# A change to a kernel

A Trainium2 kernel in raw Bass. Each change is traced through the code before it is run; then its result is given, and at the end why.

## The inputs

The reference program's inputs, by name, type and shape:

~~~text
L0_attn_hidden_states: float32 [8, 256, 256]
L0_attn_Wi: float32 [256, 256]
L0_attn_Wf: float32 [256, 256]
L0_attn_Wg: float32 [256, 256]
L0_attn_g_norm_weight: float32 [256]
L0_attn_Wo: float32 [256, 256]
L0_ffn_gate_w: float32 [8, 256]
L0_ffn_router_bias: float32 [8]
L0_ffn_W1: float32 [8, 256, 176]
L0_ffn_W3: float32 [8, 256, 176]
L0_ffn_W2: float32 [8, 176, 256]
L0_ffn_sw1: float32 [352, 256]
L0_ffn_sw3: float32 [352, 256]
L0_ffn_sw2: float32 [256, 352]
L1_attn_Wq: float32 [256, 256]
L1_attn_bq: float32 [256]
L1_attn_Wk: float32 [256, 256]
L1_attn_bk: float32 [256]
L1_attn_Wv: float32 [256, 256]
L1_attn_bv: float32 [256]
L1_attn_Wo: float32 [256, 256]
L1_attn_bo: float32 [256]
L1_ffn_gate_w: float32 [256, 16]
L1_ffn_expert_bias: float32 [16]
L1_ffn_shared_gate_w: float32 [256, 128]
L1_ffn_shared_up_w: float32 [256, 128]
L1_ffn_shared_down_w: float32 [128, 256]
L1_ffn_experts_gate_up: float32 [16, 256, 256]
L1_ffn_experts_down: float32 [16, 128, 256]
~~~

## The kernel

This version passes the check below. Parts that the changes do not touch are left out, as marked.

~~~python
import numpy as np
import concourse.bass as bass
from concourse import mybir
from contextlib import ExitStack
F32 = mybir.dt.float32
F16 = mybir.dt.float16
I32 = mybir.dt.int32
ALU = mybir.AluOpType
ACT = mybir.ActivationFunctionType
AX = mybir.AxisListType
P = 128
HALF = P // 2
D = 256
KD = D // P
# ... lines 15 to 19 left out
B, S = 8, 256
BT = S // P
T = B * S
NTT = T // P
GT = 4
NG = NTT // GT
GW = GT * P
# ... lines 27 to 29 left out
SCORE_SCALE = 0.5
# ... lines 31 to 50 left out
Q = 32
def macaron_kernel(nc, a, out):
    ctx = ExitStack()
    with ctx:
# ... lines 55 to 59 left out
        XT = sb("XT", [P, KD, T])
        XN = sb("XN", [P, NTT, ROW])
        Y2 = sb("Y2", [P, NTT, D])
        ident = sb("ident", [P, P])
        ones = sb("ones", [P, P])
# ... lines 65 to 75 left out
        epsc = sb("epsc", [P, 1])
# ... lines 77 to 80 left out
        for n, m in (("f0", MOE0), ("f1", MOE1)):
            w2 = w2_at[:, :].rearrange("p (k e d) -> p k e d", k=len(m.KH), e=m.E)
            LAYERS[n] = dict(
                m=m,
                router=sb(n + "_router", [P, KD, Q]),
                bias=sb(n + "_bias", [P, m.E]),
                w13=w13_at[:, 0:KD * m.E * 2 * m.H].rearrange("p (k e h) -> p k e h", k=KD, e=m.E),
                w2=[w2[0:kp, k] for k, kp in enumerate(m.KH)],
# ... lines 89 to 92 left out
        hw = {n: sb("h_" + n, [P, KD, D]) for n in ("wf", "wi", "wg", "wo")}
        hnorm = sb("h_norm", [P, KD])
# ... lines 95 to 99 left out
        st = sb("st", [P, NTT, 6])
        mv = sb("mv", [P, NTT, 2])
        sd = sb("sd", [P, NTT])
        rs = sb("rs", [P, NTT])
        shift = sb("shift", [P, NTT])
        wts = sb("wts", [P, 2, NTT])
        slots = sb("slots", [P, 2, NTT], I32)
# ... lines 107 to 129 left out
        f_score = c(NTT * MAXE)
        f_sel = c(GT * MAXE)
        f_tmp = c(GT * MAXE)
        f_all = c(NTT * MAXE)
        f_oh = [c(NTT * MAXE), c(NTT * MAXE)]
# ... lines 135 to 137 left out
        f_top = c(2, NTT)
        f_sum = c(NTT)
        f_slotf = c(2, NTT)
# ... lines 141 to 172 left out
        f_sg = [c(GW) for _ in range(2)]
        HTS = 9
        f_HT = c(HTS, GW)
        c = Carve()
        g_keep = [c(GW) for _ in range(KD)]
        g_in = [c(GW) for _ in range(KD)]
        g_si = [c(GW) for _ in range(KD)]
        g_t1 = [c(GW) for _ in range(KD)]
        g_o = [c(GW) for _ in range(KD)]
# ... lines 182 to 187 stand in the diff
        c = Carve()
        c.at = tiles_at
        qT = c(2, KD, S)
        kT = c(2, KD, S)
        vv = c(2, BT, D)
        pm = [c(2, S) for _ in range(2)]
        pT = [c(2, S) for _ in range(2)]
        fT = c(2, KD, S)
        mx = [c(2) for _ in range(2)]
# ... lines 197 to 199 left out
        bank = [ctx.enter_context(nc.psum_tensor(f"bank{i}", [P, 512], F32)) for i in range(8)]
        x_rows = nc.dram_tensor("slot_rows", (MAXE * SPACE, ROW), F32, kind="Internal").ap()
        y_slots = nc.dram_tensor("result_slots", (MOE1.TILES * P, D), F32, kind="Internal").ap()
        y_rows = {n: nc.dram_tensor(n + "_result_rows", (2 * T + L["m"].TILES * P, D), F32, kind="Internal").ap()
# ... lines 204 to 206 left out
        order = [("const", [(ident, a["ident"]), (ones, a["ones"]), (ones16, a["ones16"]),
                            (before16, a["before16"]), (iota, a["iota"]),
                            (tokens16, a["tokens16"]), (spare, a["spare"])])]
        for n in ("f0", "h", "f1", "a"):
            if n in LAYERS:
                L = LAYERS[n]
                order.append((n + "_router", [(L["router"][:, :, 0:L["m"].E], a[n + "_router"]), (L["bias"], a[n + "_bias"])]))
                order.append((n + "_shared", [(L["s1"], a[n + "_s1"]), (L["s3"], a[n + "_s3"]), (L["s2"], a[n + "_s2"])]))
                k0 = 0
                w2 = []
                for k, kp in enumerate(L["m"].KH):
                    w2.append((L["w2"][k], a[n + "_w2"][k0:k0 + kp]))
                    k0 += kp
                order.append((n + "_experts", [(L["w13"], a[n + "_w13"])] + w2))
            elif n == "h":
                order.append(("h", [(hw[k], a["h_" + k]) for k in hw] + [(hnorm, a["h_norm"])]))
            else:
                order.append(("a", [(aw[k], a["a_" + k]) for k in aw]
                              + [(abq, a["a_bq"]), (abk, a["a_bk"]), (abv, a["a_bv"]), (abo, a["a_bo"])]))
        for name, parts in order:
            loads[name] = (sem("in_" + name), 16 * len(parts))
        def load_now(eng, name):
            for dst, src in dict(order)[name]:
                full = dst[tuple(slice(None) for _ in dst.shape)]
# ... lines 231 to 252 left out
        UNITS = [(0, 2), (2, 4), (4, 6), (6, 8), (8, 12), (12, 16)]
        def stage(number, kind, prev):
            nd = BY_DVE[kind]
            copies = 2 * NG
            totals = dict(stats=NTT, aggr=NG, stdev=NG, rstd=NG, xn_dve=NG * nd, xn_act=NG * (GT - nd),
                          xT_psum=copies, xT=copies)
            mixes = kind in LAYERS
            if kind == "a":
                totals |= {k: len(UNITS) for k in ("aggr", "stdev", "rstd")}
            if kind != "h":
                totals["shift"] = totals["rstd"]
            lists = {}
            if mixes:
                m = LAYERS[kind]["m"]
                nk, tiles = len(m.KS), m.TILES
                totals |= dict(combined1=NTT, slotted=NG, rows_out=16 * 2 * NTT, rl_psum=NG, rl_copied=NG, lg_psum=NG, scored=NG,
                               route=ROUTE_STEPS + 3 * (tiles // 4), both=NG, carried=NG, pos_psum=NG, listed=1, list_psum=1, experts=1, starts=1,
                               up=NG * nk, silu=NG * nk, hid=NG * nk, down=NTT, shared_added=NTT)
                if prev is None:
                    totals |= dict(ends=1, filled=16 * m.E)
                totals |= dict(dest=tiles // 4)
                totals |= {k: tiles for k in ("r_xT_psum", "r_xT", "r_up", "r_silu", "r_hid", "r_hT_psum",
                                              "r_hT", "r_down", "r_y")}
                lists = dict(row_in=[16 * rows_due(m, tiles - 1, q) for q in range(R)], y_out=[16 * turns(tiles, q) for q in range(R)],
# ... lines 277 to 284 stand in the diff
                totals |= {k: B * HEADS for k in ("mx", "nm", "ri", "pT_psum")}
                totals |= dict(pT0=B * KD, pT1=B * KD)
            got = {k: count(k, n) for k, n in totals.items()}
            got |= {k: [count(f"{k}{q}", n) for q, n in enumerate(each)] for k, each in lists.items()}
            got |= dict(kind=kind, prev=prev, mixes=mixes, nd=nd, x_new=count(f"x_new{number % 2}", NTT))
            return got
        stages, prev = [], None
        kinds = ["f0", "h", "f0", "f1", "a", "f1"]
        for number, kind in enumerate(kinds):
            prev = stage(number, kind, prev)
            stages.append(prev)
# ... lines 296 to 298 left out
        def early(s):
            return s["prev"] is not None and s["prev"]["kind"] == "a"
# ... lines 301 to 307 left out
            return (h // 4, h % 4) if h >= 0 else (-1, 0)
        out_stored = sem("out_stored")
        def normalised(eng, s, g, t):
            nd = s["nd"]
            if t < nd:
                eng.wait_ge(*s["xn_dve"](nd * g + t + 1))
            else:
                eng.wait_ge(*s["xn_act"]((GT - nd) * g + t - nd + 1))
        HELD = {"f0": 2, "f1": NG}
# ... lines 317 to 323 stand in the diff
            return not known(j) or j >= n
        def sequences(body):
            for b in range(B):
                body(b, b % 2)
        def before(b, c):
            return (b, c - 1) if c else (b - 1, KD - 1)
        block = ctx.enter_context(nc.Block())
        @block.sync
        def _(sp):
# ... lines 333 to 348 left out
            for n, s in enumerate(stages):
# ... lines 350 to 353 left out
                if s["prev"] is None:
# ... lines 355 to 362 left out
                def starts(which, first, n, at):
                    _, got = nc.values_load_multi_w_load_instructions(
                        f_start[0:1, which, first:first + n], engines=(mybir.EngineType.SP,), min_val=0,
                        max_val=E * SPACE - P,
                        skip_runtime_bounds_check_because="the vector engine has limited them to the regions")
                    for k in range(n):
                        rows[which][first + k] = got[k]
                def load_rows(j):
# ... lines 371 to 374 left out
                    if j == 0:
                        if s["prev"] is None:
                            sp.wait_ge(*s["filled"](16 * E))
                        sp.wait_ge(*s["rows_out"](16 * 2 * NTT))
# ... lines 379 to 395 left out
                first = y_rows[s["kind"]][0:T, :].rearrange("(u t p) d -> u p t d", t=2, p=P)
                second = y_rows[s["kind"]][T:2 * T, :].rearrange("(u t p) d -> u p t d", t=2, p=P)
                for u in range(2 * NG):
                    sp.dma_start(XN[:, 2 * u:2 * u + 2, 0:D], first[u]).then_inc(s["y_in"][u].sem, 16)
                    sp.dma_start(Y2[:, 2 * u:2 * u + 2, :], second[u]).then_inc(s["y_in"][u].sem, 16)
                if s["prev"] is None:
# ... lines 402 to 414 left out
        def _(pool):
            for n in LAYERS:
                pool.memset(LAYERS[n]["router"][:, :, :], 0.0).then_inc(routers_set, 1)
            pool.memset(epsc[:, :], EPS).then_inc(eps_set, 1)
# ... lines 419 to 422 left out
            def in_turn(s, g, t):
                if early(s) and g == 0:
                    pool.wait_ge(*s["prev"]["s_psum"](12 + t))
# ... lines 426 to 437 left out
            for n, s in enumerate(stages):
# ... lines 439 to 457 left out
                if follows and follows["kind"] == "a":
                    for b in range(B):
                        span = slice(BT * b, BT * (b + 1))
# ... lines 461 to 465 left out
        def _(act):
            act.wait_ge(eps_set, 1)
            act.activation(unused[:, :], epsc[:, :], ACT.Sqrt)
            def stdev(s, g):
                act.wait_ge(*s["aggr"](g + 1))
                act.activation(sd[:, bass.ds(g * GT, GT)], mv[:, bass.ds(g * GT, GT), 1], ACT.Sqrt,
                               bias=epsc[:, :]).then_inc(s["stdev"].sem, 1)
            def normalise(s, g):
                act.wait_ge(*s["shift"](g + 1))
                for i in range(GT * g + s["nd"], GT * (g + 1)):
                    act.activation(XN[:, i, 0:D], X[:, i, :], ACT.Identity, scale=rs[:, i:i + 1],
                                   bias=shift[:, i:i + 1]).then_inc(s["xn_act"].sem, 1)
            def unit_stdev(s, n):
                first, end = UNITS[n]
                act.wait_ge(*s["aggr"](n + 1))
                act.activation(sd[:, first:end], mv[:, first:end, 1], ACT.Sqrt, bias=epsc[:, :]).then_inc(s["stdev"].sem, 1)
            def unit_normalise(s, n):
                act.wait_ge(*s["shift"](n + 1))
                for i in range(*UNITS[n]):
                    act.activation(XN[:, i, 0:D], X[:, i, :], ACT.Identity, scale=rs[:, i:i + 1],
                                   bias=shift[:, i:i + 1]).then_inc(s["xn_act"].sem, 1)
            def copy_pair(s, g, h, b):
                act.wait_ge(*s["xT_psum"](2 * g + h + 1))
                at = (GT * g + 2 * h) * P
                act.activation(XT[:, :, at:at + 2 * P], bank[b][:, :].rearrange("p (k n) -> p k n", k=KD),
                               ACT.Copy).then_inc(s["xT"].sem, 1)
            def copy_pairs(s, g, banks):
                copy_pair(s, g, 0, banks[0])
                copy_pair(s, g, 1, banks[1])
            def logits(s, g):
                act.wait_ge(*s["rl_psum"](g + 1))
                act.activation(lgT, logits_bank(s, g)[:, 0:P], ACT.Copy).then_inc(s["rl_copied"].sem, 1)
            def score(s, g):
                E = LAYERS[s["kind"]]["m"].E
                act.wait_ge(*s["lg_psum"](g + 1))
                act.activation(f_score[:, g * GT * E:(g + 1) * GT * E].rearrange("p (t e) -> p t e", e=E),
                               scores_bank(s, g)[:, 0:P].rearrange("p (t q) -> p t q", q=Q)[:, :, 0:E],
                               ACT.Sigmoid).then_inc(s["scored"].sem, 1)
            def mixture(s):
# ... lines 505 to 507 left out
                def shared_silu(n):
# ... lines 509 to 512 left out
                    act.activation(f_sg[n % 2][0:kp, :], bank[2 + n % 2][0:kp, :], ACT.Silu).then_inc(s["silu"].sem, 1)
                if not early(s):
                    stdev(s, 0)
                    normalise(s, 0)
                for g in range(EARLY if early(s) else 0, NG):
# ... lines 518 to 522 left out
                    if g == 0 and nk > 1:
                        stdev(s, g + 1)
# ... lines 525 to 527 left out
                    if g + 1 < NG and not (g == 0 and nk > 1):
                        stdev(s, g + 1)
# ... lines 530 to 538 left out
                def xT(j):
# ... lines 540 to 543 left out
                    act.activation(xsT[q % 2], bank[q % 2][:, 0:D].rearrange("p (k n) -> p k n", k=KD),
                                   ACT.Copy).then_inc(s["r_xT"].sem, 1)
                def silu(j):
# ... lines 547 to 550 left out
                    act.activation(sg[q % 2][:, 0:m.H], bank[2 + q % 2][:, 0:m.H], ACT.Silu).then_inc(s["r_silu"].sem, 1)
                def y(j):
# ... lines 553 to 556 left out
                    act.activation(ys[q], bank[6 + q % 2][:, 0:D], ACT.Copy).then_inc(s["r_y"].sem, 1)
                def full_tile(j):
                    silu(j)
                    xT(j + 2)
                    if j >= 2:
                        y(j - 2)
                def split_pair(a):
# ... lines 564 to 567 left out
                    if b + 2 < m.TILES:
                        xT(a + 2)
                        xT(b + 2)
                    y(a - 1)
                xT(0)
                xT(1)
                for j in range(m.FULL):
                    full_tile(j)
                for a in range(m.FULL, m.TILES, 2):
                    split_pair(a)
                y(m.TILES - 2)
                y(m.TILES - 1)
# ... lines 580 to 631 stand in the diff
                    act.wait_ge(*s["q_psum"](b + 1))
                    for c in range(KD):
                        act.activation(qT[:, side, c, :], bank[1][:, c * S:(c + 1) * S], ACT.Identity,
                                       bias=abq[:, c:c + 1]).then_inc(s["q"].sem, 1)
                def keys(b, side):
                    act.wait_ge(*s["k_psum"](b + 1))
                    for c in range(KD):
                        act.activation(kT[:, side, c, :], bank[1][:, c * S:(c + 1) * S], ACT.Identity,
                                       bias=abk[:, c:c + 1]).then_inc(s["k"].sem, 1)
                def exps(b, c):
                    for h in range(2):
# ... lines 643 to 646 left out
                        for q in range(BT):
                            act.activation(pm[h][:, q, :], bank[2 + h][:, q * S:(q + 1) * S], ACT.Exp,
                                           scale=SCORE_SCALE, bias=nm[h][:, q:q + 1],
                                           accum_out=sm[h][:, q:q + 1]).then_inc(s["exp"].sem, 1)
                def copy_pT(b, c):
                    act.wait_ge(*s["pT_psum"](HEADS * b + 2 * c + 1))
                    if after(b, 1) or c:
                        act.wait_ge(*s["f_psum"](KD * b + c))
                    act.activation(pT[0], bank[4][:, :].rearrange("p (k n) -> p k n", k=2),
                                   ACT.Copy).then_inc(s["pT0"].sem, 1)
                def features(b, c, side):
                    act.wait_ge(*s["f_psum"](KD * b + c + 1))
                    act.activation(fT[:, side, c, :], bank[6][:, c * S:(c + 1) * S], ACT.Copy).then_inc(s["fT"].sem, 1)
                def step(b, side):
                    for c in range(KD):
# ... lines 662 to 670 left out
                        if b in TRANSPOSED_AT:
                            copy_pair(s, TRANSPOSED_AT[b], c, 0)
# ... lines 673 to 676 left out
                        if at == 2 and 0 <= g <= EARLY:
                            copy_pair(follows, g, 0, 0)
# ... lines 679 to 682 left out
                        if at == 0 and 0 <= g <= EARLY:
                            stdev(follows, g)
                        if at == 1 and 0 <= g <= EARLY:
                            normalise(follows, g)
                        if at == 2 and 0 <= g <= EARLY:
                            copy_pair(follows, g, 1, 1)
# ... lines 689 to 692 left out
                copy_pair(s, 0, 0, 0)
# ... lines 694 to 698 left out
                copy_pair(s, 0, 1, 6)
# ... lines 700 to 712 left out
        def _(pe):
            loaded(pe, "const")
            def keep_busy(n, b):
                for _ in range(n):
                    pe.transpose(bank[b][:, 0:P], ident[:, :], ident[:, :])
            def transpose_pair(s, g, h, b):
                for t in (2 * h, 2 * h + 1):
                    normalised(pe, s, g, t)
                    for k in range(KD):
                        at = k * 2 * P + t % 2 * P
                        last = pe.transpose(bank[b][:, at:at + P], XN[:, GT * g + t, k * P:(k + 1) * P], ident[:, :])
                last.then_inc(s["xT_psum"].sem, 1)
            def transpose_pairs(s, g, banks):
                for h in range(2):
                    if g:
                        pe.wait_ge(*s["xT"](2 * (g - 1) + h + 1))
                    transpose_pair(s, g, h, banks[h])
            def logits(s, g):
                L = LAYERS[s["kind"]]
                pe.wait_ge(*s["xT"](2 * (g + 1)))
                for k in range(KD):
                    for t in range(GT):
                        last = pe.matmul(logits_bank(s, g)[t * Q:(t + 1) * Q, 0:P], L["router"][:, k, :],
                                         XT[:, k, (GT * g + t) * P:(GT * g + t + 1) * P],
# ... lines 737 to 741 left out
            def logits_back(s, g):
                pe.wait_ge(*s["rl_copied"](g + 1))
                if early(s) and g == EARLY:
                    pe.wait_ge(*s["prev"]["x_new"](NTT))
                if g:
                    placed(s, g)
                pe.transpose(scores_bank(s, g)[:, 0:P], lgT, ident[:, :]).then_inc(s["lg_psum"].sem, 1)
# ... lines 749 to 760 left out
            def mixture(s):
# ... lines 762 to 774 left out
                def shared_down(g):
                    pe.wait_ge(*s["hid"](nk * (g + 1)))
                    for h in range(2):
                        if g >= HELD[s["kind"]] + 2:
                            pe.wait_ge(*s["shared_added"](GT * (g - 2) + 2 * (h + 1)))
                        elif 0 < g < HELD[s["kind"]]:
                            pe.wait_ge(*s["shared_added"](GT * (g - 1) + 2 * (h + 1)))
# ... lines 782 to 793 left out
                for g in range(EARLY if early(s) else 0, NG):
# ... lines 795 to 803 left out
                    if g == 0:
# ... lines 805 to 807 left out
                        if s["prev"] is not None and s["prev"]["mixes"]:
                            pe.wait_ge(*s["prev"]["shared_added"](NTT))
# ... lines 810 to 836 left out
                def xT(j):
# ... lines 838 to 841 left out
                    for k in range(KD):
                        last = pe.transpose(bank[q % 2][:, k * P:(k + 1) * P], xs[:, q, k * P:(k + 1) * P], ident[:, :])
                    last.then_inc(s["r_xT_psum"].sem, 1)
                chosen = [{}, {}]
                def experts(which, first, n, at):
                    _, got = nc.values_load_multi_w_load_instructions(
                        f_eid[0:1, which, first:first + n], engines=(mybir.EngineType.PE,), min_val=0, max_val=E - 1,
                        skip_runtime_bounds_check_because="the vector engine has limited them to the experts")
                    for k in range(n):
                        chosen[which][first + k] = got[k]
                def whose(j):
                    if j < m.FULL:
                        return [(slice(0, P), bass.ds(chosen[0][j], 1))]
                    e = j - m.FULL
                    return [(slice(0, HALF), bass.ds(chosen[1][e], 1)), (slice(HALF, P), slice(e, e + 1))]
# ... lines 857 to 866 left out
                def hid(j):
# ... lines 868 to 871 left out
                    for k, kp in enumerate(m.KH):
                        last = pe.transpose(bank[4 + q % 2][0:kp, k * P:(k + 1) * P],
                                            hh[q % 2][:, k * kp:(k + 1) * kp], ident[:, :])
                    last.then_inc(s["r_hT_psum"].sem, 1)
                def down(j):
# ... lines 877 to 880 left out
                    for k, kp in enumerate(m.KH):
# ... lines 882 to 885 left out
                def full_tile(j):
# ... lines 887 to 890 left out
                    xT(j + 2)
# ... lines 892 to 895 left out
                def split_pair(a):
# ... lines 897 to 904 left out
                    if b + 2 < m.TILES:
                        xT(a + 2)
                        xT(b + 2)
# ... lines 908 to 914 left out
                xT(0)
                xT(1)
                for j in range(m.FULL):
                    full_tile(j)
                for a in range(m.FULL, m.TILES, 2):
                    split_pair(a)
                down(m.TILES - 2)
                down(m.TILES - 1)
                pe.wait_ge(*s["r_y"](m.TILES))
                for n in range(HELD_UP[nk], NG * nk):
                    shared_up(n)
                for g in range(HELD[s["kind"]], NG):
# ... lines 927 to 958 stand in the diff
                        i = GT * g + t
                        if i >= 2:
                            pe.wait_ge(*s["x_new"](i - 1))
                        for c in range(KD):
                            last = pe.matmul(bank[6 + t % 2][:, 0:D], g_t[:, g % 2, c, t * P:(t + 1) * P], hw["wo"][:, c, :],
                                             start=(c == 0), stop=(c == KD - 1))
# ... lines 965 to 976 stand in the diff
            def attention(s):
                follows = s["next"]
                loaded(pe, "a")
                def project(b, w, psum):
                    for c in range(KD):
                        for k in range(KD):
                            last = pe.matmul(bank[1][:, c * S:(c + 1) * S], aw[w][:, k, c * P:(c + 1) * P],
                                             XT[:, k, b * S:(b + 1) * S], start=(k == 0), stop=(k == KD - 1))
                    last.then_inc(psum.sem, 1)
                def queries(b):
                    pe.wait_ge(*s["xT"](b + 1))
# ... lines 988 to 990 left out
                def keys(b):
                    pe.wait_ge(*s["q"](KD * (b + 1)))
                    g, at = ripe(b - 1, 1)
                    if at == 3 and 0 <= g < EARLY:
                        pe.wait_ge(*follows["xT"](2 * (g + 1)))
                    project(b, "wk", s["k_psum"])
                def values(b, side):
                    pe.wait_ge(*s["xT"](b + 1))
# ... lines 999 to 1002 left out
                    for t in range(BT):
                        for k in range(KD):
                            last = pe.matmul(bank[7][:, t * D:(t + 1) * D], XT[:, k, (BT * b + t) * P:(BT * b + t + 1) * P],
                                             aw["wv"][:, k, :], start=(k == 0), stop=(k == KD - 1))
                    last.then_inc(s["v_psum"].sem, 1)
                def scores(b, c, side):
                    if c == 0:
                        pe.wait_ge(*s["k"](KD * (b + 1)))
                    if b == 0 and c == 0:
                        pe.wait_ge(*s["prev"]["shared_added"](NTT))
                    if after(b, 1) or c:
                        pe.wait_ge(*s["exp"](BT * (HEADS * b + 2 * c)))
                    for q in range(BT):
                        for h in range(2):
                            r = slice(h * HD, (h + 1) * HD)
# ... lines 1018 to 1020 left out
                def transpose_weights(b, c):
                    for h in range(2):
# ... lines 1023 to 1026 left out
                        for k in range(BT):
                            for q in range(BT):
                                last = pe.transpose(bank[4 + h][:, k * S + q * P:k * S + (q + 1) * P],
                                                    pm[h][:, q, k * P:(k + 1) * P], ident[:, :])
                        last.then_inc(s["pT_psum"].sem, 1)
                def features(b, c, side):
# ... lines 1033 to 1043 left out
                    last.then_inc(s["f_psum"].sem, 1)
                def project_out(b, side):
                    pe.wait_ge(*s["fT"](KD * (b + 1)))
                    if not known(b) or b + 2 < B:
                        pe.wait_ge(*s["v"](b + 3))
                    else:
                        pe.wait_ge(*s["x_new"](BT * b))
                    for t in range(BT):
                        for c in range(KD):
                            last = pe.matmul(bank[7][:, t * D:(t + 1) * D], fT[:, side, c, t * P:(t + 1) * P],
                                             aw["wo"][:, c, :], start=(c == 0), stop=(c == KD - 1))
                    last.then_inc(s["o_psum"].sem, 1)
                def step(b, side):
                    for c in range(KD):
# ... lines 1058 to 1067 left out
                        if b in TRANSPOSED_AT:
                            pe.wait_ge(*s["xT"](2 * TRANSPOSED_AT[b] + c))
# ... lines 1070 to 1075 left out
                        if c == 1 and b:
                            project_out(b - 1, 1 - side)
                        if at == 1 and 0 < g <= EARLY:
                            positions(follows, g - 1)
                        if at == 2 and 0 <= g <= EARLY:
                            if g:
                                placed(follows, g)
                            else:
                                pe.wait_ge(*s["xT"](2 * NG))
# ... lines 1085 to 1110 left out
        def _(dve):
            def constants():
# ... lines 1113 to 1115 left out
                dve.tensor_scalar(region[:, :], iota[:, 0:MAXE], float(SPACE), None, ALU.mult).then_inc(numbers_set, 1)
# ... lines 1117 to 1128 left out
            def shared_add(s, g):
                for h in range(2):
                    dve.wait_ge(*s["down"](GT * g + 2 * (h + 1)))
                    for t in (2 * h, 2 * h + 1):
                        i = GT * g + t
                        dve.scalar_tensor_tensor(X[:, i, :], down_bank(s, g, h)[:, t % 2 * D:(t % 2 + 1) * D], 0.5, X[:, i, :],
                                                 ALU.mult, ALU.add).then_inc(s["shared_added"].sem, 1)
            def combine(s, g):
# ... lines 1137 to 1140 left out
                dve.wait_ge(*s["shared_added"](GT * (g + 1)))
                for u in (2 * g, 2 * g + 1):
                    combine_pair(s, u)
            def combine_pair(s, u):
                dve.wait_ge(*s["y_in"][u](32))
                for i in (2 * u, 2 * u + 1):
                    dve.scalar_tensor_tensor(X[:, i, :], XN[:, i, 0:D], wts[:, 0, i:i + 1], X[:, i, :],
                                             ALU.mult, ALU.add).then_inc(s["combined1"].sem, 1)
                for i in (2 * u, 2 * u + 1):
                    dve.wait_ge(*s["combined1"](i + 1))
                    dve.scalar_tensor_tensor(X[:, i, :], Y2[:, i, :], wts[:, 1, i:i + 1], X[:, i, :],
                                             ALU.mult, ALU.add).then_inc(s["x_new"].sem, 1)
            def taken(s, g):
                if s["prev"] is None:
                    dve.wait_ge(x_in[g], 16)
                else:
                    if s["prev"]["mixes"]:
                        combine(s["prev"], g)
                    dve.wait_ge(*s["prev"]["x_new"](GT * (g + 1)))
# ... lines 1160 to 1170 left out
            def unit(s, n):
                first, end = UNITS[n]
# ... lines 1173 to 1176 left out
            def unit_scales(s, n):
                span = slice(*UNITS[n])
                dve.wait_ge(*s["stdev"](n + 1))
                dve.reciprocal(rs[:, span], sd[:, span]).then_inc(s["rstd"].sem, 1)
                dve.wait_ge(*s["rstd"](n + 1))
                dve.scalar_tensor_tensor(shift[:, span], mv[:, span, 0], -1.0, rs[:, span],
                                         ALU.mult, ALU.mult).then_inc(s["shift"].sem, 1)
            def scales(s, g):
                span = slice(GT * g, GT * (g + 1))
                dve.wait_ge(*s["stdev"](g + 1))
                dve.reciprocal(rs[:, span], sd[:, span]).then_inc(s["rstd"].sem, 1)
                dve.wait_ge(*s["rstd"](g + 1))
                dve.scalar_tensor_tensor(shift[:, span], mv[:, span, 0], -1.0, rs[:, span],
                                         ALU.mult, ALU.mult).then_inc(s["shift"].sem, 1)
            def normalise(s, g):
                for i in range(GT * g, GT * g + s["nd"]):
                    dve.tensor_scalar(XN[:, i, 0:D], X[:, i, :], mv[:, i, 0:1], rs[:, i:i + 1],
                                      ALU.subtract, ALU.mult).then_inc(s["xn_dve"].sem, 1)
            def scale_all(s, g):
                span = slice(GT * g, GT * (g + 1))
                dve.wait_ge(*s["stdev"](g + 1))
                dve.reciprocal(rs[:, span], sd[:, span]).then_inc(s["rstd"].sem, 1)
                dve.wait_ge(*s["rstd"](g + 1))
                normalise(s, g)
            def routing(s):
# ... lines 1202 to 1220 left out
                def choose(g, first=True, second=True):
                    span = slice(GT * g, GT * (g + 1))
# ... lines 1223 to 1245 left out
                                          by_expert(f_oh[1], g), ALU.add).then_inc(s["both"].sem, 1)
                def place(g):
                    span = slice(GT * g, GT * (g + 1))
# ... lines 1249 to 1254 left out
                    dve.tensor_copy(slots[:, :, span], f_slotf[:, :, span]).then_inc(s["slotted"].sem, 1)
# ... lines 1256 to 1258 left out
                def tile_lists():
                    if s["prev"] is None:
                        dve.tensor_copy(f_end[:, 0:E], carry(NG)).then_inc(s["ends"].sem, 1)
                    full, half = f_tilf[:, 0, 0:E], f_tilf[:, 1, 0:E]
# ... lines 1263 to 1285 left out
                    dve.tensor_tensor(f_diag, ident[:, 0:HALF].unsqueeze(1).broadcast_to((P, 3, HALF)),
                                      f_list[:, :].unsqueeze(2).broadcast_to((P, 3, HALF)), ALU.mult).then_inc(s["listed"].sem, 1)
# ... lines 1288 to 1332 left out
                def shared_hidden(first, end):
                    for n in range(first, end):
# ... lines 1335 to 1339 left out
                        dve.tensor_tensor(f_HT[0:kp, n % HTS, :], f_sg[n % 2][0:kp, :], bank[4 + n % 2][0:kp, :],
                                          ALU.mult).then_inc(s["hid"].sem, 1)
# ... lines 1342 to 1344 left out
            def mixture(s):
# ... lines 1346 to 1357 left out
                if not early(s):
                    arrive(0)
                    if s["prev"] is None:
# ... lines 1361 to 1409 left out
                def hid(j):
# ... lines 1411 to 1414 left out
                    dve.tensor_tensor(hh[q % 2][:, 0:m.H], sg[q % 2][:, 0:m.H], bank[2 + q % 2][:, m.H:2 * m.H],
                                      ALU.mult).then_inc(s["r_hid"].sem, 1)
                def hidT(j):
# ... lines 1418 to 1421 left out
                    for k, kp in enumerate(m.KH):
# ... lines 1423 to 1443 left out
                    split_pair(a)
                weights()
                shared_hidden(HELD_UP[nk], NG * nk)
                if s["next"] is None or s["next"]["kind"] != "h":
                    for g in range(HELD[s["kind"]], NG - 1):
                        shared_add(s, g)
                assert steps[0] == ROUTE_STEPS + 3 * (NT // 4), steps
            def recurrence(s):
                def front(g):
# ... lines 1453 to 1462 stand in the diff
                                                          ALU.mult, ALU.add)
                        last.then_inc(s["scan"].sem, 1)
                def back(g):
# ... lines 1466 to 1482 stand in the diff
                        dve.scalar_tensor_tensor(X[:, i, :], bank[6 + i % 2][:, 0:D], g_rms[:, i:i + 1], X[:, i, :],
                                                 ALU.mult, ALU.add).then_inc(s["x_new"].sem, 1)
                for g in range(2):
                    taken(s, g)
                    moments(s, g)
                    scale_all(s, g)
                for g in range(NG):
                    front(g)
# ... lines 1491 to 1505 stand in the diff
                r = ahead["routing"] = routing(follows)
                def values(b, side):
                    dve.wait_ge(*s["v_psum"](b + 1))
                    if after(b, 2):
                        dve.wait_ge(*s["f_psum"](KD * (b - 1)))
                    dve.tensor_tensor(vv[:, side], bank[7][:, :].rearrange("p (t d) -> p t d", t=BT),
                                      abv[:, :].unsqueeze(1).broadcast_to((P, BT, D)), ALU.add).then_inc(s["v"].sem, 1)
                def maxima(b, c):
                    dve.wait_ge(*s["s_psum"](KD * b + c + 1))
                    for h in range(2):
# ... lines 1516 to 1519 left out
                        dve.tensor_scalar(nm[h], mx[h], -SCORE_SCALE, None, ALU.mult).then_inc(s["nm"].sem, 1)
                def copy_pT(b, c):
                    dve.wait_ge(*s["pT_psum"](HEADS * b + 2 * c + 2))
                    if after(b, 1) or c:
                        dve.wait_ge(*s["f_psum"](KD * b + c))
                    dve.tensor_copy(pT[1], bank[5][:, :].rearrange("p (k n) -> p k n", k=2)).then_inc(s["pT1"].sem, 1)
                def weights(b, c):
                    for h in range(2):
# ... lines 1528 to 1531 left out
                        for q in range(BT):
                            dve.tensor_scalar(pm[h][:, q, :], pm[h][:, q, :], ri[h][:, q:q + 1], None,
                                              ALU.mult).then_inc(s["pm"].sem, 1)
                def add_out(b):
                    dve.wait_ge(*s["o_psum"](b + 1))
                    dve.wait_ge(*s["bo"](b + 1))
                    for t in range(BT):
                        x = X[:, BT * b + t, :]
                        dve.tensor_tensor(x, bank[7][:, t * D:(t + 1) * D], x, ALU.add).then_inc(s["x_new"].sem, 1)
                def step(b, side):
                    for c in range(KD):
                        if b < B:
                            maxima(b, c)
                        if c == 0 and b >= 2:
                            add_out(b - 2)
# ... lines 1547 to 1559 left out
                        if at == 0 and 0 < g <= EARLY:
                            r["choose"](g - 1, second=False)
# ... lines 1562 to 1567 left out
                        if c == 0 and b in (1, 2):
                            dve.wait_ge(*s["prev"]["x_new"](GT * (b + 2)))
# ... lines 1570 to 1574 left out
                        if 2 * b + c < NG:
                            combine_pair(s["prev"], NG + 2 * b + c)
                        if at == 1 and 0 < g <= EARLY:
                            r["place"](g - 1)
                        if at == 0 and 0 < g <= EARLY:
                            r["choose"](g - 1, first=False)
                    if b == B:
                        add_out(b - 1)
                def arrive(n):
                    first, end = UNITS[n]
                    dve.wait_ge(*s["prev"]["shared_added"](GT * (first // GT + 1)))
                    combine_pair(s["prev"], n)
                    dve.wait_ge(*s["prev"]["x_new"](end))
                    statistics(s, first, end)
# ... lines 1589 to 1597 left out
                dve.wait_ge(*s["prev"]["shared_added"](NTT))
# ... lines 1599 to 1610 left out
def constants():
    k = np.arange(P)
    return {
        "ident": np.eye(P, dtype=np.float32),
# ... lines 1615 to 1665 left out
~~~

## The check

Each version is built for the chip and then run in the instruction-level simulator with its race detector on. The run must end, and the outputs must be finite and agree with the reference within bounds. A version can fail by a data race, a semaphore race, a deadlock, NaN or inf, wrong values, a read of memory that it has not written, or a refusal by the build. The simulator fills memory that was never written with NaN and refuses most reads of bytes that still belong to an earlier tile. The race detector takes semaphore waits and drains, with what follows from them, as order. Queue order serves between TensorE's matmuls and transposes, except in the row-tile case below; on another engine it does not order a compute instruction's write after an earlier compute instruction's read, whatever the distance. It also counts as data races, when nothing orders them, two engines on one PSUM bank and 32-partition quadrant, reads included; two matmuls from different row tiles of one tiling mode into one bank and quadrant; and two Pool instructions in which different Q7 cores both read or both write the same 16 partitions, the cores being counted from each operand's start partition. A wait on an engine's compute instruction covers its earlier compute instructions. Most reads of SBUF or PSUM bytes last written under another tensor's name are refused, padding included.

## Change 1, to the kernel above

~~~diff
--- before.py
+++ after.py
@@ -182,6 +182,7 @@
         g_so = [c(GW) for _ in range(KD)]
         g_sq = c(2, KD, GW)
         g_gw = [c(GW) for _ in range(KD)]
+        g_rows = c(P)
         g_ms = c(NTT)
         g_rms = c(NTT)
         g_t = c(2, KD, GW)
@@ -277,8 +278,8 @@
                              y_in=[32] * (2 * NG))
             elif kind == "h":
                 totals |= {k: KD * NG for k in ("f_psum", "i_psum", "g_psum", "keep", "in_", "si", "sq", "t1",
-                                                "t2", "scan", "gw", "so", "t3", "t")}
-                totals |= dict(ms_psum=NG, ms=NG // 2, rms=NG // 2, o_psum=NTT)
+                                                "scan", "gw", "so", "t")}
+                totals |= dict(ms_psum=NG, ms_rows=NG, ms_back=NG, ms=NG, rms=NG, o_psum=NTT)
             else:
                 totals |= dict(q_psum=B, q=B * KD, k_psum=B, k=B * KD, v_psum=B, v=B, s_psum=B * KD,
                                f_psum=B * KD, fT=B * KD, o_psum=B, bo=B, exp=B * 2 * HEADS, pm=B * 2 * HEADS)
@@ -317,7 +318,11 @@
         HELD_UP = {len(MOE0.KS): 11, len(MOE1.KS): NG}
         def down_bank(s, g, half):
             held = g - HELD[s["kind"]]
-            return bank[(6, 7)[half] if held < 0 or held % 2 == 0 else (2, 4)[half]]
+            return bank[(6, 7)[half] if held < 0 or held % 2 == 0 else (4, 5)[half]]
+        def gate_bank(g, k, c):
+            return bank[2 + (3 * KD * g + KD * k + c) % 4]
+        def means(g):
+            return bank[1][:, P * (1 + g % 2):P * (2 + g % 2)]
         def known(j):
             return isinstance(j, int)
         def after(j, n):
@@ -580,52 +585,68 @@
                 for n in range(HELD_UP[nk], NG * nk):
                     shared_silu(n)
             def recurrence(s):
-                def first(g):
+                def forget(g):
                     for c in range(KD):
                         n = KD * g + c
-                        f, i, gate = (bank[2 + (3 * n + k) % 4][:, :] for k in range(3))
                         act.wait_ge(*s["f_psum"](n + 1))
                         if g:
                             act.wait_ge(*s["scan"](n - KD + 1))
-                        act.activation(g_keep[c], f, ACT.Sigmoid).then_inc(s["keep"].sem, 1)
-                        act.activation(g_in[c], f, ACT.Sigmoid, scale=-1.0).then_inc(s["in_"].sem, 1)
-                        if c and g + 1 < NG:
-                            copy_pair(s, g + 1, 0, 0)
-                        act.wait_ge(*s["i_psum"](n + 1))
-                        act.activation(g_si[c], i, ACT.Sigmoid).then_inc(s["si"].sem, 1)
-                        if c and g + 1 < NG:
-                            copy_pair(s, g + 1, 1, 0)
-                        act.wait_ge(*s["g_psum"](n + 1))
-                        if g >= 2:
-                            act.wait_ge(*s["ms_psum"](g - 1))
-                        act.activation(g_sq[:, g % 2, c, :], gate, ACT.Square).then_inc(s["sq"].sem, 1)
-                        if g:
-                            act.wait_ge(*s["t"](n - KD + 1))
-                        act.activation(g_gw[c], gate, ACT.Copy, scale=hnorm[:, c:c + 1]).then_inc(s["gw"].sem, 1)
-                def mean_squares(half):
-                    act.wait_ge(*s["ms_psum"](2 * half + 2))
-                    act.activation(g_ms[:, 2 * GT * half:2 * GT * (half + 1)], bank[1][:, 2 * GT * half:2 * GT * (half + 1)],
-                                   ACT.Sqrt, scale=1.0 / D, bias=epsc[:, :]).then_inc(s["ms"].sem, 1)
-                def second(g):
+                        act.activation(g_keep[c], gate_bank(g, 0, c)[:, :], ACT.Sigmoid).then_inc(s["keep"].sem, 1)
+                        act.activation(g_in[c], gate_bank(g, 0, c)[:, :], ACT.Sigmoid, scale=-1.0).then_inc(s["in_"].sem, 1)
+                def squares(g):
+                    act.wait_ge(*s["ms_psum"](g + 1))
+                    if g:
+                        act.wait_ge(*s["ms_back"](g))
+                    act.activation(g_rows, bank[1][:, 0:P], ACT.Copy).then_inc(s["ms_rows"].sem, 1)
+                def inputs(g):
+                    for c in range(KD):
+                        act.wait_ge(*s["i_psum"](KD * g + c + 1))
+                        act.activation(g_si[c], gate_bank(g, 1, c)[:, :], ACT.Silu).then_inc(s["si"].sem, 1)
+                def gate(g, c):
+                    n = KD * g + c
+                    act.wait_ge(*s["g_psum"](n + 1))
+                    if g >= 2:
+                        act.wait_ge(*s["ms_psum"](g - 1))
+                    act.activation(g_sq[:, g % 2, c, :], gate_bank(g, 2, c)[:, :], ACT.Square).then_inc(s["sq"].sem, 1)
+                    if g:
+                        act.wait_ge(*s["t"](n - KD + 1))
+                    act.activation(g_gw[c], gate_bank(g, 2, c)[:, :], ACT.Copy, scale=hnorm[:, c:c + 1]).then_inc(s["gw"].sem, 1)
+                def output(g):
                     for c in range(KD):
                         n = KD * g + c
                         act.wait_ge(*s["scan"](n + 1))
                         if g:
                             act.wait_ge(*s["t"](n - KD + 1))
-                        act.activation(g_so[c], g_o[c], ACT.Sigmoid).then_inc(s["so"].sem, 1)
+                        act.activation(g_so[c], g_o[c], ACT.Silu).then_inc(s["so"].sem, 1)
+                def mean_squares(g):
+                    act.wait_ge(*s["ms_back"](g + 1))
+                    act.activation(g_ms[:, GT * g:GT * (g + 1)], means(g).rearrange("p (t q) -> p t q", q=Q)[:, :, 0],
+                                   ACT.Sqrt, scale=1.0 / D, bias=epsc[:, :]).then_inc(s["ms"].sem, 1)
                 act.activation(unused[:, :], epsc[:, :], ACT.Sqrt)
                 loaded(act, "h")
                 stdev(s, 0)
                 copy_pairs(s, 0, (0, 1))
-                stdev(s, 1)
                 for g in range(NG):
-                    first(g)
+                    forget(g)
+                    if g == 0:
+                        stdev(s, 1)
+                    else:
+                        squares(g - 1)
+                    inputs(g)
+                    if g + 1 < NG:
+                        copy_pair(s, g + 1, 0, 0)
+                    gate(g, 0)
+                    if g + 1 < NG:
+                        copy_pair(s, g + 1, 1, 0)
+                    gate(g, 1)
+                    if g == NG - 1:
+                        squares(g)
+                    output(g)
                     if g + 2 < NG:
                         stdev(s, g + 2)
-                    if g == 2:
-                        mean_squares(0)
-                    second(g)
-                mean_squares(1)
+                    if g:
+                        mean_squares(g - 1)
+                mean_squares(NG - 1)
             def attention(s):
                 follows = s["next"]
                 def queries(b, side):
@@ -927,32 +948,52 @@
                     shared_down(g)
             def recurrence(s):
                 loaded(pe, "h")
+                released = [s["in_"], s["in_"], s["si"], s["si"], s["gw"], s["gw"]]
+                def product(g, k, c):
+                    w, psum = (("wf", s["f_psum"]), ("wi", s["i_psum"]), ("wg", s["g_psum"]))[k]
+                    m = 3 * KD * g + KD * k + c
+                    if m >= 4:
+                        before_g, order = divmod(m - 4, 3 * KD)
+                        pe.wait_ge(*released[order](KD * before_g + order % KD + 1))
+                    for kk in range(KD):
+                        last = pe.matmul(gate_bank(g, k, c)[:, :], hw[w][:, kk, c * P:(c + 1) * P],
+                                         XT[:, kk, g * GW:(g + 1) * GW], start=(kk == 0), stop=(kk == KD - 1))
+                    last.then_inc(psum.sem, 1)
+                def next_pair(g, h):
+                    pe.wait_ge(*s["xT"](2 * g + h))
+                    transpose_pair(s, g, h, 0)
                 def project(g):
                     pe.wait_ge(*s["xT"](2 * (g + 1)))
+                    product(g, 0, 0)
+                    product(g, 0, 1)
+                    if g:
+                        squares(g - 1)
+                    else:
+                        pe.wait_ge(*s["prev"]["shared_added"](NTT))
+                    product(g, 1, 0)
+                    product(g, 1, 1)
+                    if g:
+                        squares_back(g - 1)
+                    if g + 1 < NG:
+                        next_pair(g + 1, 0)
+                    product(g, 2, 0)
+                    if g + 1 < NG:
+                        next_pair(g + 1, 1)
+                    product(g, 2, 1)
+                def squares(g):
+                    pe.wait_ge(*s["sq"](KD * (g + 1)))
+                    if g:
+                        pe.wait_ge(*s["ms_rows"](g))
                     for c in range(KD):
-                        n = KD * g + c
-                        for k, (w, psum) in enumerate((("wf", s["f_psum"]), ("wi", s["i_psum"]), ("wg", s["g_psum"]))):
-                            m = 3 * n + k
-                            if m >= 4:
-                                pe.wait_ge(*(s["in_"], s["t1"], s["gw"])[(m - 4) % 3]((m - 4) // 3 + 1))
-                            for kk in range(KD):
-                                last = pe.matmul(bank[2 + m % 4][:, :], hw[w][:, kk, c * P:(c + 1) * P],
-                                                 XT[:, kk, g * GW:(g + 1) * GW], start=(kk == 0), stop=(kk == KD - 1))
-                            last.then_inc(psum.sem, 1)
-                            if g + 1 < NG and c and k < 2:
-                                pe.wait_ge(*s["xT"](2 * (g + 1) + k))
-                                transpose_pair(s, g + 1, k, 0)
-                        if c == 0 and g:
-                            squares(g - 1)
-                def squares(g):
-                    if g == 2:
-                        pe.wait_ge(*s["ms"](1))
-                    pe.wait_ge(*s["sq"](KD * (g + 1)))
-                    for t in range(GT):
-                        for c in range(KD):
-                            last = pe.matmul(bank[1][:, GT * g + t:GT * g + t + 1], g_sq[:, g % 2, c, t * P:(t + 1) * P], ones[:, 0:1],
+                        for t in range(GT):
+                            last = pe.matmul(bank[1][t * Q:(t + 1) * Q, 0:P], ones[:, 0:Q], g_sq[:, g % 2, c, t * P:(t + 1) * P],
                                              start=(c == 0), stop=(c == KD - 1))
                     last.then_inc(s["ms_psum"].sem, 1)
+                def squares_back(g):
+                    pe.wait_ge(*s["ms_rows"](g + 1))
+                    if g >= 2:
+                        pe.wait_ge(*s["ms"](g - 1))
+                    pe.transpose(means(g), g_rows, ident[:, :]).then_inc(s["ms_back"].sem, 1)
                 def project_out(g):
                     pe.wait_ge(*s["t"](KD * (g + 1)))
                     for t in range(GT):
@@ -965,12 +1006,13 @@
                         last.then_inc(s["o_psum"].sem, 1)
                 transpose_pair(s, 0, 0, 0)
                 transpose_pair(s, 0, 1, 1)
-                pe.wait_ge(*s["prev"]["shared_added"](NTT))
                 for g in range(NG):
                     project(g)
+                    if g == NG - 1:
+                        squares(g)
                     if g >= 2:
                         project_out(g - 2)
-                squares(NG - 1)
+                squares_back(NG - 1)
                 project_out(NG - 2)
                 project_out(NG - 1)
                 keep_busy(24, 0)
@@ -1453,10 +1495,8 @@
                     for c in range(KD):
                         n = KD * g + c
                         dve.wait_ge(*s["si"](n + 1))
-                        dve.tensor_tensor(g_t1[c], g_si[c], bank[2 + (3 * n + 1) % 4][:, :], ALU.mult).then_inc(s["t1"].sem, 1)
+                        dve.tensor_tensor(g_t1[c], g_si[c], g_in[c], ALU.mult).then_inc(s["t1"].sem, 1)
                         dve.wait_ge(*s["t1"](n + 1))
-                        dve.tensor_tensor(g_t1[c], g_t1[c], g_in[c], ALU.mult).then_inc(s["t2"].sem, 1)
-                        dve.wait_ge(*s["t2"](n + 1))
                         for b in range(GW // S):
                             seq = slice(b * S, (b + 1) * S)
                             last = dve.tensor_tensor_scan(g_o[c][:, seq], g_keep[c][:, seq], g_t1[c][:, seq], 0.0,
@@ -1466,17 +1506,15 @@
                     for c in range(KD):
                         n = KD * g + c
                         dve.wait_ge(*s["so"](n + 1))
-                        dve.tensor_tensor(g_so[c], g_o[c], g_so[c], ALU.mult).then_inc(s["t3"].sem, 1)
-                        dve.wait_ge(*s["t3"](n + 1))
                         dve.wait_ge(*s["gw"](n + 1))
                         if g >= 2:
                             dve.wait_ge(*s["o_psum"](GT * (g - 1)))
                         dve.tensor_tensor(g_t[:, g % 2, c, :], g_so[c], g_gw[c], ALU.mult).then_inc(s["t"].sem, 1)
-                def output_scales(half):
-                    span = slice(2 * GT * half, 2 * GT * (half + 1))
-                    dve.wait_ge(*s["ms"](half + 1))
+                def output_scales(g):
+                    span = slice(GT * g, GT * (g + 1))
+                    dve.wait_ge(*s["ms"](g + 1))
                     dve.reciprocal(g_rms[:, span], g_ms[:, span]).then_inc(s["rms"].sem, 1)
-                    dve.wait_ge(*s["rms"](half + 1))
+                    dve.wait_ge(*s["rms"](g + 1))
                 def add_out(s, g):
                     for i in range(GT * g, GT * (g + 1)):
                         dve.wait_ge(*s["o_psum"](i + 1))
@@ -1491,15 +1529,15 @@
                     if g + 2 < NG:
                         taken(s, g + 2)
                         moments(s, g + 2)
-                        scale_all(s, g + 2)
-                    if g == 2:
-                        output_scales(0)
                     if g >= 2:
+                        output_scales(g - 2)
                         add_out(s, g - 2)
                     back(g)
-                output_scales(1)
-                add_out(s, NG - 2)
-                add_out(s, NG - 1)
+                    if g + 2 < NG:
+                        scale_all(s, g + 2)
+                for g in (NG - 2, NG - 1):
+                    output_scales(g)
+                    add_out(s, g)
             def attention(s):
                 loaded(dve, "a")
                 follows = s["next"]
~~~

### Trace

Step 1, the hunks in order.
- Carve: `g_rows = c(P)`, 512 bytes per partition, placed before `g_ms`.
- Totals: `t2`, `t3` go; `ms_rows`, `ms_back` arrive; `ms` and `rms` become NG = 4.
- `down_bank`: held odd groups move from banks 2/4 to 4/5. `gate_bank` and `means` (bank 1, columns 128:256 or 256:384) are new.
- ACT recurrence: split into `forget`, `squares`, `inputs`, `gate`, `output` and a `mean_squares` per group; Silu replaces Sigmoid.
- PE recurrence: products reordered, `squares` puts four 32-row blocks into bank 1 columns 0:128, and `squares_back` transposes `g_rows`. The wait on `shared_added(NTT)` moves inside `project(0)`.
- DVE recurrence: `t2`/`t3` operations removed, scales per group, `scale_all` moved after `back`.

Step 2, `down_bank`. For f0, HELD is 2, so group 3 uses banks 4 and 5. `shared_down(3)` waits `hid(nk * 4)`, so the readers of banks 4 and 5 by the last shared up products are finished. In the next stage h, `product(0,0,0)` and `product(0,0,1)` take banks 2 and 3, and bank 4 comes with m = 2, after `pe.wait_ge(*s["prev"]["shared_added"](NTT))`. Banks 2 and 3 were last read before that `hid` count, given that the left-out lines of `shared_hidden` wait for the silu they read. In f0 followed by f1, the bank order up to the `shared_added` wait is in left-out lines and is not judged.

Step 3, does the moved wait deadlock? The old code needed `shared_added(NTT)` before any product, so DVE reaches it without a product. Here it is needed only before the i products. No new cycle.

Step 4, the bank release table. m = 6g + 2k + c. For g = 1, k = 0, c = 0: m - 4 = 2, order 2, wait `si(1)`; m = 2 was the i product of c = 0 in bank 4, and m = 6 gives bank 2 + 6 % 4 = 4. Matches. For m = 8: order 4, `gw(1)`. For m = 10: before_g = 1, order 0, `in_(3)`. Each is the last ACT reader of that bank, since DVE no longer reads the i bank.

Step 5, SBUF buffers. `g_t1[c]` is rewritten by DVE after `si(n+1)`; ACT issued that after waiting `scan(n - KD + 1)` in `forget`, so the old scan's read is ordered. `g_si` and `g_in` are rewritten after the same scan wait, and scan follows `t1`. `g_o[c]` is rewritten by the scan of g+1 after `si` of g+1, which follows `output(g)` on ACT. `g_so` and `g_gw` wait on `t`. `g_sq` waits `ms_psum(g - 1)`, which is `squares(g - 2)`. `g_rows` waits `ms_back(g)`, the transpose that read it. Values agree: i·sigmoid(i)·sigmoid(-f), then o·sigmoid(o).

Step 6, can the queues stall? Middle trip g = 2: PE `squares(1)` needs `sq(4)`, from ACT's `gate(1,1)`. ACT `squares(1)` needs `ms_psum(2)`. DVE `output_scales(0)` needs `ms(1)`, issued at ACT's g = 1. `add_out(0)` needs `project_out(0)`, issued after `project(2)`, whose last products need only `in_(5)` and `in_(6)`. Last trip: PE `squares(3)` needs `sq(8)`, from `gate(3,1)`, issued after `gate(3,0)`, which needs `t(5)` from `back(2)`. ACT `squares(3)` needs `ms_back(3)`, from `project(3)`. No cycle appears.

Step 7, the layout of the means. `ones[:, 0:Q]` as stationary gives the token sums on rows 32t to 32t+31. The transpose gives column 32t for tile t, which `[:, :, 0]` reads. The c-outer loop keeps an accumulation open in each of four quadrants, and the Trainium skill, on PSUM, makes the written bits separate per quadrant, so `start` on one does not clear another. Both operands span 128 partitions, so there is one row tile.

Step 8, who touches bank 1, and is each pair ordered? The accesses for the mean squares are:
- PE `squares(g)`, columns 0:128, all quadrants
- ACT `squares(g)`, which reads them
- PE `squares_back(g)`, which writes `means(g)`
- ACT `mean_squares(g)`, which reads it

Disjoint columns do not help: the PSUM page of the Trainium skill says that two engines in one bank and quadrant collide even at other addresses.

ACT's order in trip 1 is `forget(1)`, `squares(0)`, `inputs(1)`, `copy_pair(2,0)`, `gate(1,0)`, `copy_pair(2,1)`, `gate(1,1)`, `output(1)`, `stdev(3)`, `mean_squares(0)`. PE next runs `project(2)`: `xT(6)` is met by `copy_pair(2,1)`; m = 12 and 13 need `si(3)` and `si(4)`; then `squares(1)` waits `sq(4)`, met by `gate(1,1)`, and `ms_rows(1)`, met by ACT `squares(0)`. Every one of these ACT instructions precedes `mean_squares(0)`. Nothing after `gate(1,1)` is waited for.

In the other direction, `mean_squares(0)` waits `ms_back(1)`, from `project(1)`. `output(1)` waits `scan(4)` and `t(2)` at most, and `stdev(3)` waits `aggr(4)`; none depends on PE `squares(1)`. So PE's write of bank 1 and ACT's read of bank 1 columns 128:256 are unordered, in all four quadrants.

Step 9, could another wait cover it? `if g >= 2: pe.wait_ge(*s["ms"](g - 1))` stands in `squares_back`, after `squares`, and at g = 1 is absent. `project_out(0)`, whose waits on `x_new` imply `ms(1)`, is issued after `project(2)`. `transpose_pair` waits come from `next_pair(3, ...)`, also later. The removed code had `if g == 2: pe.wait_ge(*s["ms"](1))` ahead of its matmuls, and its `mean_squares(0)` waited `ms_psum(2)`; both protections are gone. The same gap appears between `squares(2)` and `mean_squares(1)`: `project_out(0)` gives only `ms(1)`, not `ms(2)`. For `squares(3)` and `mean_squares(2)`, ACT waits `ms_psum(4)` first, so that pair is ordered.

Step 10, the rest. `squares_back(g)` waits `ms_rows(g + 1)`, an ACT instruction later than `mean_squares(g - 1)`, so it is ordered. `g_rows` is written before the transpose reads it. Operands are legal: ACT reads PSUM, PE writes PSUM in fp32. Growth is 512 bytes, with the total not formable.

Step 11, weighing. One fault is found, and it holds by structure: bank 1 is written by PE `squares(1)` and read by ACT `mean_squares(0)` with no order between them, in the first recurrence stage. No build refusal, stall or wrong value is found ahead of it. The forecast is that the race detector reports a PSUM bank conflict.

Verdict before the run: it fails with a data race (chance of passing: 4 in 100).

### Result

The version failed with a data race.

~~~text
PsumBankConflict: PSUM bank conflict (core 0): Activation READ(bank1) and the earlier PE WRITE(bank1) both use PSUM bank 1, partitions 0-31, and nothing orders them: the earlier instruction is PE instruction #571 and engine Activation is only synchronized with PE instructions through #562.
Prior Instruction I-6637 :  PE Matmult out=[dt.float32@bank1_set:[[512, 32], [1, 128]]] in=[dt.float32@arena_set+7680:[[14400, 128], [1, 128]], dt.float32@ones_set:[[128, 128], [1, 32]]] start_tensor_calc=False stop_tensor_calc=True tile_size=(128, 32) tile_position=(0, 0) 
Current Instruction I-3132 : ACT Activation wait:S[ms_back]>=1 out=[dt.float32@arena_set+9344:[[14400, 128], [1, 4]]] in=[dt.float32@bank1_set+128:[[512, 128], [32, 4]], dt.float32@epsc_set:[[1, 128], [1, 1]], 0.00390625, 0] func=ActivationFunctionType.Sqrt  update:S[ms]++1
~~~

## Trying a fix

Steps 8 and 9 found it: `ms_back>=1` marks `mean_squares(0)`; PE #571 is in `squares(1)`, beyond #562. Step 10 errs for `squares_back(3)`: `ms_rows(4)` precedes `mean_squares(2)` on ACT. Both PE writers need `ms(g)`, except `squares(3)`, which ACT itself awaits before `mean_squares(2)`.

~~~diff
--- before.py
+++ after.py
@@ -985,4 +985,6 @@
                     if g:
                         pe.wait_ge(*s["ms_rows"](g))
+                    if 0 < g < NG - 1:
+                        pe.wait_ge(*s["ms"](g))
                     for c in range(KD):
                         for t in range(GT):
@@ -992,6 +994,6 @@
                 def squares_back(g):
                     pe.wait_ge(*s["ms_rows"](g + 1))
-                    if g >= 2:
-                        pe.wait_ge(*s["ms"](g - 1))
+                    if g:
+                        pe.wait_ge(*s["ms"](g))
                     pe.transpose(means(g), g_rows, ident[:, :]).then_inc(s["ms_back"].sem, 1)
                 def project_out(g):
~~~

PE now writes bank 1 in `squares(1)` and `squares(2)` only after the preceding `mean_squares`, and `squares_back(3)` follows `mean_squares(2)`. The new risk is a stall: `ms(1)` needs `scan(4)`, `t(2)` and `aggr(4)`, and `ms(3)` needs `ms_psum(4)`, `scan(8)` and `t(6)`, all reachable from earlier PE work. No count or space changes. A further fault in left-out lines, such as users of banks 4 and 5, remains possible, but a pass is likely. Chance of passing: 84 in 100.

The patched version passed the check.

The run confirms that the patch closes the reported race without a stall; the patched version was not run on a chip. The patch cures the fault. The second hunk matters only at g = 3, since `squares(g)` waits `ms(g)` earlier, and no run tested it alone. PE's `squares(1)` and `squares(2)` can no longer overlap ACT's `output`. Another place, not run: `mean_squares(g - 1)` ahead of ACT's `gate(g, 1)`.

## Why change 1 failed

The deciding rule is stated by the check and the PSUM page of the Trainium skill: two engines may not use one bank and 32-partition quadrant together, whatever the columns, so the alternating columns of `means` do not help. Before the change, the wait on `ms(1)` at g = 2 and one read per two groups, after `ms_psum`, kept the pair apart.

A chip would be harmed if the two overlap in time: `PSUM_COLLISION`, status 1004 and wrong read data.

The trace in hindsight. The forecast was right. Step 8 decided it, by listing the users of bank 1 and showing both directions open for `squares(1)` and `mean_squares(0)`.

Step 10 is false: "an ACT instruction later than `mean_squares(g - 1)`, so it is ordered". This holds for g = 1 and 2. At g = 3 ACT issues `squares(3)` before `output(3)` and `mean_squares(2)`, and PE's `squares_back(3)` waits `ms_rows(4)` and `ms(2)`, while `mean_squares(2)` gives `ms(3)`. That write and read were unordered too (by the code; no run reported it).

The second gap of step 9, `squares(2)` against `mean_squares(1)`, is real by the code (no run reported it). The patched version orders both pairs. Step 2 rested partly on left-out lines.

To carry over. When a PSUM reduction changes from one read per half to one per group in a shared bank, check each write against the previous group's read by bank and quadrant, not columns, and redo the last trip where the issue order differs.
